# A change to a kernel

A Trainium2 kernel in raw Bass. Each change is traced through the code before it is run; then its result is given, and at the end why.

## The inputs

The reference program's inputs, by name, type and shape:

~~~text
L0_attn_x: float32 [8, 512, 512]
L0_attn_Wq: float32 [512, 1024]
L0_attn_Wk: float32 [512, 256]
L0_attn_Wv: float32 [512, 256]
L0_attn_Wo: float32 [1024, 512]
L0_attn_lambda_q1: float32 [32]
L0_attn_lambda_k1: float32 [32]
L0_attn_lambda_q2: float32 [32]
L0_attn_lambda_k2: float32 [32]
L0_attn_gn_w: float32 [1024]
L0_attn_gn_b: float32 [1024]
L0_ffn_gate_w: float32 [8, 512]
L0_ffn_w_gate: float32 [8, 512, 352]
L0_ffn_w_up: float32 [8, 512, 352]
L0_ffn_w_down: float32 [8, 352, 512]
~~~

## The kernel

This version passes the check below. Parts that the changes do not touch are left out, as marked.

~~~python
from contextlib import ExitStack
import math
import numpy as np
import concourse.bass as bass
from concourse import mybir
F32 = mybir.dt.float32
F32R = mybir.dt.float32r
BF16 = mybir.dt.bfloat16
I32 = mybir.dt.int32
U32 = mybir.dt.uint32
ALU = mybir.AluOpType
ACT = mybir.ActivationFunctionType
AX = mybir.AxisListType.X
P = 128
B, T, D = 8, 512, 512
H, KV, DH = 16, 4, 32
HD = 2 * DH
RK = H // KV
NT = T // P
DC = D // P
FC = H * HD // P
E, TOPK, I = 8, 2, 352
N = B * T
R = N + P
MT = (TOPK * N + E * (P - 1)) // P + 1
# ... lines 26 to 31 stand in the diff
UNITS = [(0, (0, 1)), (0, (2, 3)), (1, (0, 1)), (1, (2, 3))] + [(i, (h,)) for i in (2, 3) for h in range(RK)]
NU = len(UNITS)
UB = NU * KV
assert UB % 6 == 0
LAG_T, LAG_V = 3, 4
SEQ = [("q", 2), ("q", 3), ("k", 1), ("q", 4), ("q", 5), ("q", 6), ("q", 7), ("k", 0), ("q", 0), ("q", 1), ("v", 0), ("v", 1)]
PER = len(SEQ)
NGRP = PER - 2
HEAD = [("k", 0), ("q", 0), ("q", 1), ("v", 0), ("v", 1)]
LEAD = len(HEAD)
STARTS = {0: 0, 4: 1, 8: 2, 12: 3, 16: 4, 24: 5, 27: 6, 33: 7, 36: 8, 39: 9, 42: 10, 44: 11}
THIS_BATCH = 7
GROUP_COUNT = 64
X_ROUND, X_LOW = 31, 32
# ... lines 46 to 59 left out
def layer_kernel(nc, x, xT_d, wT_d, wv_d, wo_d, lam_d, gnw_d, gnb_d, gate_d, wg_d, wu_d, wd_d,
                 rope_d, ident_d, identb_d, maskb_d, tri_d, avg_d, small_d, plan_d, out):
    x1_dram = nc.dram_tensor("x1_rows", [N, D], F32, kind="Internal").ap()
    xs_dram = nc.dram_tensor("expert_in_rows", [E * R, D], F32, kind="Internal").ap()
    ys_dram = nc.dram_tensor("expert_out_rows", [MT * P, D], F32, kind="Internal").ap()
    wsplit_dram = nc.dram_tensor("wqk_split", [P, NGRP, DC, 2, P], F32, kind="Internal").ap()
    parts_dram = nc.dram_tensor("parts_rows", [2, 2, P, T], F32, kind="Internal").ap()
    xint_dram = nc.dram_tensor("xT_rows", [P, B, DC, T], F32, kind="Internal").ap()
    with ExitStack() as keep:
        def sbk(name, shape, dt=F32):
            return keep.enter_context(nc.sbuf_tensor(name, shape, dt))
        ident = sbk("ident", [P, P])
        ones = sbk("ones", [P, P])
        slots = sbk("slots", [P, N // P, TOPK], U32)
        wts = sbk("wts", [P, N // P, TOPK])
# ... lines 75 to 80 stand in the diff
                        ident, ones, slots, wts, msum)
# ... lines 82 to 100 stand in the diff
                    ident, ones, slots, wts, msum):
    with ExitStack() as ctx:
        def sb(name, shape, dt=F32):
            return ctx.enter_context(nc.sbuf_tensor(name, shape, dt))
        def pb(name, shape, dt=F32):
            return ctx.enter_context(nc.psum_tensor(name, shape, dt))
        def sem(name):
            return ctx.enter_context(nc.semaphore(name))
        wqk = [sb(f"wqk{r}", [P, DC, 2, P], F32R) for r in range(2)]
        wv = sb("wv", [P, DC, 2, KV * HD], F32R)
        wo = sb("wo", [P, FC, D])
        gate = sb("gate", [P, DC, E])
        rope_t = sb("rope_t", [P, 4, T])
        identb = sb("identb", [P, P], BF16)
# ... lines 115 to 126 left out
        xh = sb("xh", [P, DC, T], F32R)
        xl = sb("xl", [P, DC, T], F32R)
        turned = sb("turned", [P, T])
        swapped = sb("swapped", [P, T])
        parts = [sb(f"parts{r}", [P, 2, T], F32R) for r in range(2)]
# ... lines 132 to 155 left out
        x1 = sb("x1", [P, NT, D])
# ... lines 157 to 173 left out
        S = [pb(f"S{r}", [P, 1024]) for r in range(2)]
        PTp = pb("PTp", [P, 512])
        O = pb("O", [P, RK, HD])
# ... lines 177 to 230 left out
        block = ctx.enter_context(nc.Block())
        waited = sem("waited")
        def apart(e):
            e.sem_inc(waited, 1)
        def at_least(e, s, v):
            if not isinstance(v, int) or v > 0:
                e.wait_ge(s, v)
        raw_flat = [w[:].rearrange("p a b -> p (a b)") for w in (ctxT, ctxn)]
        GW = DC * P
        def raw_group(i):
            w = raw_flat[i // 8][:, (i % 8) * GW:(i % 8 + 1) * GW]
            return w.rearrange("p (c f) -> p c f", c=DC)
        raw_v = raw_flat[1][:, 4 * GW:4 * GW + DC * KV * HD].rearrange("p (c f) -> p c f", c=DC)
        in_qT = [qT[1][:, 2 * i:2 * i + 2, :].rearrange("p a t -> p (a t)").rearrange("p (c s f) -> p c s f", c=DC, s=2)
                 for i in range(4)]
        in_kT = [kT[i].rearrange("p a t -> p (a t)").rearrange("p (c s f) -> p c s f", c=DC, s=2) for i in (2, 3)]
        HOME = {("k", 0): in_kT[0], ("q", 0): in_kT[1], ("q", 1): in_qT[0], ("q", 2): wqk[0][:], ("q", 3): wqk[1][:],
                ("k", 1): in_qT[1], ("q", 4): in_qT[2], ("q", 5): in_qT[3], ("q", 6): in_kT[0], ("q", 7): in_kT[1]}
        WORDER = [("k", 0), ("q", 0), ("q", 1), "v"] + SEQ[:7]
        RAW = [g for g in WORDER if g != "v"]
# ... lines 251 to 254 left out
        def half(b, idx):
# ... lines 256 to 289 left out
        def _(sp):
# ... lines 291 to 302 left out
            def spread(kind, j, n, r2, total, free):
                for side, done in ((0, hi_done), (1, lo_done)):
                    sp.wait_ge(done, n + 1)
                    apart(sp)
                    sp.dma_start(parts_dram[r2, side], parts[r2][:, side, :].bitcast(F32)).then_inc(parts_out[r2], 16)
# ... lines 308 to 311 left out
                for k in range(4):
                    here = slice(k * DH, (k + 1) * DH)
# ... lines 314 to 343 left out
            def body(b, first, last):
                for idx, (kind, j) in enumerate(SEQ[:NGRP]):
# ... lines 346 to 351 left out
                    if idx == 6 and not last:
                        if first:
                            sp.wait_ge(xint_in, 16 * (B - 1))
                        sp.dma_start(xl[:].bitcast(F32), xint_dram[:, b + 1]).then_inc(xT_in, 16)
# ... lines 356 to 368 left out
        def _(pool):
# ... lines 370 to 374 left out
            def rope(n, fill, kind):
                sin = rope_t[:, 1 if kind == "q" else 3, :]
                pool.wait_ge(prep_out, fill)
                nc.gpsimd.tensor_tensor(swapped[:], swapped[:], sin, ALU.mult).then_inc(rope_step, 1)
                pool.wait_ge(rope_step, n + 1)
                nc.gpsimd.tensor_tensor(turned[:], turned[:], swapped[:], ALU.add).then_inc(rope_done, 1)
            def low_part(n, r2):
                pool.wait_ge(hi_done, n + 1)
                nc.gpsimd.tensor_tensor(parts[r2][:, 1, :], turned[:], parts[r2][:, 0, :].bitcast(F32),
                                        ALU.subtract).then_inc(lo_done, 1)
            idx = sb("idx", [P, NT, TOPK], U32)
            idx_copied = sem("idx_copied")
            def take_slots(b):
                pool.wait_ge(slots_ready, b + 1)
                apart(pool)
                nc.gpsimd.tensor_copy(idx[:], slots[:, bass.ds(b * NT, NT), :]).then_inc(idx_copied, 1)
# ... lines 391 to 438 left out
        def _(pe):
            def fill_part(kind, j, part, w, count):
                if part == 0:
                    at_least(pe, prep_out, count - 1)
                if kind == "v":
                    here = slice((2 * j + part) * P, (2 * j + part + 1) * P)
                    o = prep[:, part * KV * HD:(part + 1) * KV * HD]
                    for c in range(DC):
                        nc.tensor.matmul(o, xh[:, c, here], wv[:, c, 0, :], start=(c == 0), stop=False)
                        nc.tensor.matmul(o, xh[:, c, here], wv[:, c, 1, :], start=False, stop=False)
                        mm = nc.tensor.matmul(o, xl[:, c, here], wv[:, c, 0, :], start=False, stop=(c == DC - 1))
                else:
                    for c in range(2 * part, 2 * part + 2):
                        nc.tensor.matmul(prep[:], w[:, c, 0, :], xh[:, c, :], start=(c == 0), stop=False)
                        nc.tensor.matmul(prep[:], w[:, c, 0, :], xl[:, c, :], start=False, stop=False)
                        mm = nc.tensor.matmul(prep[:], w[:, c, 1, :], xh[:, c, :], start=False, stop=(c == DC - 1))
                if part == 1:
                    mm.then_inc(prep_full, 1)
            def scores(b, s, u, kv):
                i, heads = UNITS[s % NU]
                if s % NU == 0:
                    idx = (-1, 1, 4, 6)[kv]
                    for k in (idx, idx - 1):
                        pe.wait_ge(stacked[half(b, k)], stack_total(b, k))
                at_least(pe, exp_done, u - 1)
                slot, w = (256, 256) if i < 2 else (512, P * (i + 1))
                for a, h in enumerate(heads):
                    for c in range(2):
# ... lines 467 to 469 left out
                        mm = nc.tensor.matmul(S[s % 2][:, o + i * P:o + (i + 1) * P], identb[:], maskb[:],
                                              start=False, stop=True)
                mm.then_inc(scores_ready, 1)
            def transposes(sl, u):
# ... lines 474 to 476 left out
                for a in range(len(heads)):
                    for j in range(i + 1):
                        o = (a * (i + 1) + j) * P
                        mm = nc.tensor.transpose(PTp[:, o:o + P], mixed[sl % 3][:, a * 256 + j * P:a * 256 + (j + 1) * P],
                                                 ident[:])
                mm.then_inc(pT_full, 1)
            def values(sl, u):
# ... lines 484 to 490 left out
                for a, h in enumerate(heads):
                    for j in range(i + 1):
                        o = (a * (i + 1) + j) * P
                        mm = nc.tensor.matmul(O[:, h, :], probsT[sl % 2][:, o:o + P], vals[kv][:, j, :],
                                              start=(j == 0), stop=(j == i))
                mm.then_inc(ctx_full, 1)
# ... lines 497 to 504 left out
            def tail_task(b, task):
                kind = task[0]
                if kind == "ctxT":
# ... lines 508 to 511 left out
                    for i in range(NT):
                        mm = nc.tensor.transpose(tail[:, i * P:(i + 1) * P], ctxn[:, i, c * P:(c + 1) * P], ident[:])
                    mm.then_inc(tail_full, 1)
# ... lines 515 to 519 left out
                elif kind == "oproj":
# ... lines 521 to 524 left out
                    for c in range(2 * q, 2 * q + 2):
                        mm = nc.tensor.matmul(tail[:], ctxT[:, c, i * P:(i + 1) * P], wo[:, c, :],
                                              start=(c == 0), stop=(c == FC - 1))
                    if q == 3:
                        mm.then_inc(tail_full, 1)
                elif kind == "xT":
# ... lines 531 to 533 left out
                    for c in range(DC):
                        mm = nc.tensor.transpose(tail[:, c * P:(c + 1) * P], x1[:, i, c * P:(c + 1) * P], ident[:])
                    mm.then_inc(tail_full, 1)
                elif kind == "logits":
                    if task[2] == 0:
                        tail_bank_free(pe, b, "logits", 0)
                    for i in range(2 * task[2], 2 * task[2] + 2):
                        for c in range(DC):
                            mm = nc.tensor.matmul(tail[:, i * E:(i + 1) * E], ctxT[:, i, c * P:(c + 1) * P],
                                                  gate[:, c, :], start=(c == 0), stop=(c == DC - 1))
                    if task[2] == 1:
                        mm.then_inc(tail_full, 1)
                else:
                    pe.wait_ge(member_ready, b + 1)
                    tail_bank_free(pe, b, *task)
                    for i in range(NT):
# ... lines 550 to 553 left out
                        mm = nc.tensor.matmul(o, tri[:], member[:, i, :], start=False, stop=True)
                    mm.then_inc(tail_full, 1)
# ... lines 556 to 593 left out
        def _(act):
# ... lines 595 to 599 left out
            def exps(s, u):
# ... lines 601 to 604 left out
                slot, w = (256 if i < 2 else 512), P * (i + 1)
# ... lines 606 to 612 left out
            def take_probsT(sl, u):
# ... lines 614 to 617 left out
                nc.scalar.activation(probsT[sl % 2][:, 0:w], PTp[:, 0:w], ACT.Copy).then_inc(pT_out, 1)
            def tail_task(b, task):
                kind = task[0]
                if kind == "ctxT":
                    c = task[1]
                    act.wait_ge(tail_full, tail_count(b, *task))
                    nc.scalar.activation(ctxT[:, c, :], tail[:], ACT.Copy).then_inc(tail_act, 1)
                elif kind == "xT":
                    act.wait_ge(tail_full, tail_count(b, *task))
                    nc.scalar.activation(ctxT[:, task[1], :], tail[:], ACT.Copy).then_inc(tail_act, 1)
# ... lines 628 to 636 left out
            def round_x(b, src):
                act.wait_ge(xT_in, 16 * (b + 1))
                nc.scalar.activation(xh[:], src, ACT.Copy).then_inc(xh_ready, 1)
# ... lines 640 to 664 left out
            for i, g in enumerate(WORDER):
                act.wait_ge(wraw_in[(0, 1, 1, 2)[i] if i < 4 else 3], 16 * ((1, 2, 2, 1)[i] if i < 4 else 7))
                if g == "v":
                    nc.scalar.activation(wv[:, :, 0, :], raw_v, ACT.Copy).then_inc(wh_ready, 1)
# ... lines 669 to 672 left out
                nc.scalar.activation(HOME[g][:, :, 0, :], raw_group(RAW.index(g)), ACT.Copy).then_inc(wh_ready, 1)
# ... lines 674 to 679 left out
        def _(dve):
# ... lines 681 to 686 left out
            def high_part(n, r2, total):
# ... lines 688 to 690 left out
                nc.vector.tensor_copy(parts[r2][:, 0, :], turned[:]).then_inc(hi_done, 1)
            def maxes(s, u):
                i, heads = UNITS[s % NU]
                dve.wait_ge(scores_ready, u + 1)
                slot, w, k = (256 if i < 2 else 512), P * (i + 1), 2 * len(heads)
# ... lines 696 to 704 left out
            def ratios(sl, u):
# ... lines 706 to 710 left out
                nc.vector.scalar_tensor_tensor(out=rr[:, i, h0:h0 + nh], in0=L[:, i, 0, h0:h0 + nh],
                                               scalar=neg_lam[:, 0:1], in1=Q[:, i, 1, h0:h0 + nh],
                                               op0=ALU.mult, op1=ALU.mult).then_inc(rho_step, 1)
            def mix(sl, u):
                i, heads = UNITS[sl % NU]
                rr = rho[sl // NU % 2]
                slot, w = (256 if i < 2 else 512), P * (i + 1)
                dve.wait_ge(rho_step, u + 1)
                at_least(dve, pT_full, u - 2)
                for a, h in enumerate(heads):
                    e1 = expd[sl % 3][:, 2 * a * slot:2 * a * slot + w]
                    e2 = expd[sl % 3][:, (2 * a + 1) * slot:(2 * a + 1) * slot + w]
                    ins = nc.vector.scalar_tensor_tensor(out=mixed[sl % 3][:, a * 256:a * 256 + w], in0=e2,
                                                         scalar=rr[:, i, h:h + 1], in1=e1, op0=ALU.mult, op1=ALU.add)
                ins.then_inc(mix_ready, 1)
            def scale_out(b, sl, u):
# ... lines 727 to 733 left out
                nc.vector.tensor_tensor(ctxn[:, i, kv * RK * HD:(kv + 1) * RK * HD].rearrange("p (h d) -> p h d", h=RK),
                                        O[:], rsum[kv % 2][:, i, 0, :].unsqueeze(2).broadcast_to([P, RK, HD]),
                                        ALU.mult).then_inc(ctx_scaled, 1)
            links = [0]
            LINKS = 21
            def link(b, ins):
                links[0] += 1
                ins.then_inc(t_step, 1)
                dve.wait_ge(t_step, b * LINKS + links[0])
            def tail_work(b, what, j):
                if what == "bn":
                    dve.wait_ge(tail_act, b * len(ACT_TAIL) + j + 1)
                    ins = nc.vector.bn_stats(out=bn[:, j, :], in_=ctxT[:, j, :])
# ... lines 747 to 749 left out
                elif what == "gstats":
                    for c in range(FC):
                        ins = nc.vector.bn_aggr(st[:, c, :], bn[:, c, :])
# ... lines 753 to 755 left out
                    nc.vector.tensor_tensor(st2[:, :, 1], st2[:, :, 1], st[:, :, 1], ALU.add).then_inc(st_ready, 1)
                elif what == "gvar":
                    dve.wait_ge(tail_full, tail_count(b, "gn", 0))
                    ins = nc.vector.tensor_copy(gst[:].rearrange("p c s -> p (c s)"), tail[:, 0:2 * FC])
                    ins.then_inc(tail_dve, 1)
                    dve.wait_ge(tail_dve, b * len(DVE_TAIL) + 1)
                    link(b, nc.vector.tensor_tensor(gvar[:], gst[:, :, 0], gst[:, :, 0], ALU.mult))
                    nc.vector.tensor_tensor(gvar[:], gst[:, :, 1], gvar[:], ALU.subtract).then_inc(gvar_ready, 1)
                elif what == "gaffine":
                    dve.wait_ge(gsd_ready, b + 1)
                    link(b, nc.vector.reciprocal(grs[:], gsd[:]))
                    link(b, nc.vector.scalar_tensor_tensor(out=gsc[:], in0=grs[:], scalar=1.0 - LAMBDA_INIT, in1=gnw[:],
                                                           op0=ALU.mult, op1=ALU.mult))
                    link(b, nc.vector.tensor_tensor(gms[:], gst[:, :, 0], gsc[:], ALU.mult))
                    link(b, nc.vector.scalar_tensor_tensor(out=gbi[:], in0=gnb[:], scalar=1.0 - LAMBDA_INIT, in1=gms[:],
                                                           op0=ALU.mult, op1=ALU.subtract))
                elif what == "norm":
                    ins = nc.vector.tensor_scalar(ctxT[:, j, :], ctxT[:, j, :], gsc[:, j:j + 1], gbi[:, j:j + 1],
                                                  ALU.mult, ALU.add)
                    if j == FC - 1:
                        ins.then_inc(norm_ready, 1)
                elif what == "resid":
# ... lines 778 to 780 left out
                    nc.vector.tensor_tensor(x1[:, j, :], tail[:], x1[:, j, :], ALU.add).then_inc(tail_dve, 1)
# ... lines 782 to 784 left out
                    ins = nc.vector.bn_aggr(mv[:, j, :], bx[:, j, :])
                    if j == NT - 1:
                        ins.then_inc(mv_ready, 1)
                elif what == "ln":
# ... lines 789 to 791 left out
                    nc.vector.tensor_scalar(x1[:, j, :], x1[:, j, :], mv[:, j, 0:1], xrs[:, j:j + 1],
                                            ALU.subtract, ALU.mult).then_inc(x1_ready, 1)
                elif what == "route":
# ... lines 795 to 798 left out
                    for i in range(NT):
                        ins = nc.vector.max(top[:, i, :], lg[:, i, :])
                    link(b, ins)
                    apart(dve)
                    for i in range(NT):
                        ins = nc.vector.max_index(topi[:, i, :], top[:, i, :], lg[:, i, :])
                    link(b, ins)
                    nc.vector.tensor_tensor(dl[:], top[:, :, 1], top[:, :, 0], ALU.subtract).then_inc(dl_ready, 1)
                    link(b, nc.vector.tensor_copy(topf[:], topi[:, :, 0:2]))
                    for k in range(TOPK):
                        ins = nc.vector.tensor_tensor(pick[:, k], small[:, 0], topf[:, :, k:k + 1].broadcast_to([P, NT, E]),
                                                      ALU.is_equal)
                    link(b, ins)
                    nc.vector.tensor_tensor(member[:], pick[:, 0], pick[:, 1], ALU.add).then_inc(member_ready, 1)
                elif what == "slots":
                    dve.wait_ge(tail_full, tail_count(b, "rank", 0))
                    nc.vector.tensor_tensor(rank[:].rearrange("p i e -> p (i e)"), tail[:, 0:NT * E],
                                            small[:, 1].rearrange("p i e -> p (i e)"), ALU.add).then_inc(tail_dve, 1)
                    dve.wait_ge(tail_dve, b * len(DVE_TAIL) + DVE_TAIL.index(("rank", 0)) + 1)
                    for k in range(TOPK):
                        nc.vector.tensor_tensor(pr[:, k], rank[:], pick[:, k], ALU.mult)
                    link(b, nc.vector.tensor_reduce(msum_t[:], member[:].rearrange("p i e -> p e i"), AX, ALU.add))
                    nc.vector.tensor_tensor(msum[:], msum[:], msum_t[:], ALU.add)
                    here = bass.ds(b * NT, NT)
                    link(b, nc.vector.tensor_reduce(slotf[:].rearrange("p k i -> p (k i)"),
                                                    pr[:].rearrange("p k i e -> p (k i) e"), AX, ALU.add))
                    nc.vector.tensor_copy(slots[:, here, :], slotf[:].rearrange("p k i -> p i k")).then_inc(slots_ready, 1)
                    dve.wait_ge(ed_ready, b + 1)
                    link(b, nc.vector.tensor_scalar(ed1[:], ed[:], 1.0, None, ALU.add))
                    link(b, nc.vector.reciprocal(wts[:, here, 0], ed1[:]))
                    nc.vector.tensor_tensor(wts[:, here, 1], ed[:], wts[:, here, 0], ALU.mult)
# ... lines 830 to 840 left out
            mine[OP0 + 26] = [("slots", 0)]
            def body(b, first, last):
                links[0] = 0
                for s, kv, u in steps(b, first, last):
# ... lines 845 to 847 left out
                    for idx in fills(s, last, 3):
                        if SEQ[idx][0] != "v":
                            high_part(group_no(b, idx), half(b, idx), stack_total(b, idx) - GROUP_COUNT)
# ... lines 851 to 859 left out
                    if s == X_LOW and not last:
                        low_x(b + 1, xl[:].bitcast(F32))
# ... lines 862 to 876 left out
            def low_x(b, src):
                dve.wait_ge(xh_ready, b + 1)
                nc.vector.tensor_tensor(xl[:], src, xh[:].bitcast(F32), ALU.subtract).then_inc(xl_ready, 1)
            nc.vector.memset(ones[:], 1.0)
            nc.vector.memset(msum[:], 0.0)
            nc.vector.memset(eps_t[:], EPS).then_inc(lam_step, 1)
            low_x(0, x1[:])
            def low_w(i):
                g = WORDER[i]
                dve.wait_ge(wh_ready, i + 1)
                if g == "v":
                    raw, home = raw_v, wv[:]
                else:
                    raw, home = raw_group(RAW.index(g)), HOME[g]
                nc.vector.tensor_tensor(home[:, :, 1, :], raw, home[:, :, 0, :].bitcast(F32), ALU.subtract).then_inc(wl_ready, 1)
            for i in range(3):
                low_w(i)
            dve.wait_ge(consts_in, 16 * NCONST)
            for i in range(LEAD - 2):
                rotate(i, i + 1, HEAD[i][0])
                low_w(3 + i)
                high_part(i, i % 2, GROUP_COUNT * (i // 2))
            for i in range(6, len(WORDER)):
                low_w(i)
            lv = lam_in[:].rearrange("p (c two) d -> p c two d", two=2)
            nc.vector.tensor_tensor(lam_pr[:], lv[:, :, 0], lv[:, :, 1], ALU.mult).then_inc(lam_step, 1)
            dve.wait_ge(lam_step, 2)
            nc.vector.tensor_reduce(lam_s[:], lam_pr[:], AX, ALU.add).then_inc(lam_step, 1)
            dve.wait_ge(lam_exp, 1)
            nc.vector.scalar_tensor_tensor(out=neg_lam[:], in0=lam_e[:, 1:2], scalar=-LAMBDA_INIT, in1=lam_e[:, 0:1],
# ... lines 907 to 913 stand in the diff
        def sem(name):
            return ctx.enter_context(nc.semaphore(name))
        plan = sb("plan", [P, 2 * E + E * E + 2 * MT * E])
        zrow = sb("zrow", [P, D])
        cnt = sb("cnt", [P, E])
        padf = sb("padf", [P, E])
        padi = sb("padi", [P, E], U32)
        ni = sb("ni", [P, E], I32)
        ni2 = sb("ni2", [P, E], I32)
        nt = sb("nt", [P, E])
        gap = sb("gap", [P, E])
        sf = sb("sf", [P, N // P * TOPK])
        so = sb("so", [P, N // P * TOPK])
        hop = sb("hop", [P, E - 1, N // P * TOPK])
        cp = sb("cp", [1, E, E])
        ci = sb("ci", [1, E])
        ge = sb("ge", [1, MT, E])
        gn = sb("gn", [1, MT, E])
        ek = sb("ek", [1, MT])
        sk = sb("sk", [1, MT])
# ... lines 934 to 939 stand in the diff
        chain = sem("chain")
        pad_ready = sem("pad_ready")
        padded = sem("padded")
        block = ctx.enter_context(nc.Block())
        region = plan[:, 0:E]
        incl = plan[0:1, 2 * E:2 * E + E * E].rearrange("p (a b) -> p a b", a=E)
        kio = plan[0:1, 2 * E + E * E:2 * E + E * E + MT * E].rearrange("p (k e) -> p k e", e=E)
        @block.sync
# ... lines 948 to 953 stand in the diff
        @block.gpsimd
        def _(pool):
            pool.wait_ge(pad_ready, 1)
            for e in range(E):
                nc.gpsimd.indirect_dma_start(xs_dram, bass.IndirectOffsetOnAxis(ap=padi[:, e:e + 1], axis=0),
                                             zrow[:], None).then_inc(padded, 16)
            pool.wait_ge(padded, 16 * E)
        @block.vector
        def _(dve):
            links = [0]
            def link(ins):
                links[0] += 1
                ins.then_inc(chain, 1)
                dve.wait_ge(chain, links[0])
# ... lines 968 to 971 left out
            link(nc.vector.tensor_tensor(padf[:], cnt[:], region, ALU.add))
            nc.vector.tensor_copy(padi[:], padf[:]).then_inc(pad_ready, 1)
            link(nc.vector.tensor_scalar(nt[:], cnt[:], float(P - 1), None, ALU.add))
# ... lines 975 to 977 left out
            nc.vector.tensor_copy(sf[:], slots[:].rearrange("p t k -> p (t k)"))
            link(nc.vector.tensor_scalar(gap[:], nt[:], float(P), -float(R), ALU.mult, ALU.add))
            for e in range(1, E):
                ins = nc.vector.tensor_scalar(hop[:, e - 1, :], sf[:], float(e * R), gap[:, e - 1:e], ALU.is_ge, ALU.mult)
            link(ins)
            link(nc.vector.tensor_reduce(so[:], hop[:].rearrange("p e s -> p s e"), AX, ALU.add))
            link(nc.vector.tensor_tensor(so[:], so[:], sf[:], ALU.add))
            nc.vector.tensor_copy(out_slots[:].rearrange("p t k -> p (t k)"), so[:])
            link(nc.vector.tensor_tensor(cp[:], incl, nt[0:1, :].unsqueeze(1).broadcast_to([1, E, E]), ALU.mult))
            link(nc.vector.tensor_reduce(ci[:], cp[:], AX, ALU.add))
            link(nc.vector.tensor_tensor(ge[:], kio, ci[:].unsqueeze(1).broadcast_to([1, MT, E]), ALU.is_ge))
            link(nc.vector.tensor_tensor(gn[:], ge[:], nt[0:1, :].unsqueeze(1).broadcast_to([1, MT, E]), ALU.mult))
            nc.vector.tensor_reduce(ek[:], ge[:], AX, ALU.add)
            link(nc.vector.tensor_reduce(sk[:], gn[:], AX, ALU.add))
# ... lines 992 to 1004 stand in the diff
        def pb(name, shape):
            return ctx.enter_context(nc.psum_tensor(name, shape, F32))
# ... lines 1007 to 1037 stand in the diff
                row = nc.sync.value_load(row_tab[0:1, bass.ds(k, 1)], min_val=0, max_val=(E - 1) * R + N)
                if wait:
                    sp.wait_ge(xT_full, k - 1)
# ... lines 1041 to 1075 stand in the diff
            def pair(m):
                for r in range(2):
# ... lines 1078 to 1151 stand in the diff
                    x_transpose(k + 2, r)
                    step(k, r)
            pair(0)
            with nc.tensor.Fori(1, MT // 2 - 1) as m:
                pair(m)
            step(MT - 2, 0)
# ... lines 1158 to 1195 stand in the diff
    with ExitStack() as ctx:
        def sb(name, shape, dt=F32):
            return ctx.enter_context(nc.sbuf_tensor(name, shape, dt))
        def sem(name):
            return ctx.enter_context(nc.semaphore(name))
        G = EARLY
        ya = [sb(f"ya{r}", [P, TOPK, D]) for r in range(G)]
        x_late = sb("x_late", [P, NTT - G, D])
        res = [sb(f"res{r}", [P, D]) for r in range(G)]
        idx = [sb(f"cidx{r}", [P, TOPK], U32) for r in range(G)]
        bs = [sb(f"bs{r}", [P, 6]) for r in range(G)]
        mv = [sb(f"cmv{r}", [P, 2]) for r in range(G)]
        sd = [sb(f"sd{r}", [P, 1]) for r in range(G)]
        rs = [sb(f"rs{r}", [P, 1]) for r in range(G)]
# ... lines 1210 to 1224 left out
        waited = sem("cwaited")
        def apart(e):
            e.sem_inc(waited, 1)
        block = ctx.enter_context(nc.Block())
# ... lines 1229 to 1231 left out
        def _(sp):
            with nc.sync.Fori(1, rounds) as m:
                for r in range(G):
                    t = m * G + r
                    sp.wait_ge(idx_ready, t + 1)
                    sp.dma_start(x_late[:, bass.ds(t - G, 1), :].rearrange("p a d -> p (a d)"),
                                 x1_dram[bass.ds(t * P, P), :]).then_inc(x_in[r], 16)
        @block.gpsimd
        def _(pool):
            def gather(t, r, wait):
# ... lines 1242 to 1244 left out
                nc.gpsimd.tensor_copy(idx[r][:], slots[:, bass.ds(t, 1), :].rearrange("p a k -> p (a k)")) \
# ... lines 1246 to 1248 left out
                for k in range(TOPK):
                    nc.gpsimd.indirect_dma_start(ya[r][:, k, :], None, ys_dram,
                                                 bass.IndirectOffsetOnAxis(ap=idx[r][:, k:k + 1], axis=0)) \
# ... lines 1252 to 1254 left out
            with nc.gpsimd.Fori(1, rounds) as m:
# ... lines 1256 to 1258 left out
        def _(act):
# ... lines 1260 to 1262 left out
            def normalise(t, r):
# ... lines 1264 to 1267 left out
                act.dma_start(out_f[bass.ds(t * P, P), :], res[r][:]).then_inc(stored[r], 16)
# ... lines 1269 to 1273 left out
            with nc.scalar.Fori(1, rounds) as m:
# ... lines 1275 to 1282 left out
        def _(dve):
            nc.vector.memset(eps_t[:], EPS).then_inc(eps_set, 1)
            def weights(t):
                return wts[:, bass.ds(t, 1), :].rearrange("p a k -> p (a k)")
            def add_first(m, r):
                t = m * G + r
                dve.wait_ge(gathered[r], 32 * (m + 1))
                if isinstance(m, int):
                    xr = x_early[:, r, :]
                else:
                    xr = x_late[:, bass.ds(t - G, 1), :].rearrange("p a d -> p (a d)")
                    dve.wait_ge(x_in[r], 16 * m)
                    dve.wait_ge(stored[r], 16 * m)
                nc.vector.scalar_tensor_tensor(out=res[r][:], in0=ya[r][:, 0, :], scalar=weights(t)[:, 0:1], in1=xr,
                                               op0=ALU.mult, op1=ALU.add).then_inc(first_added, 1)
            def add_second(t, r):
                dve.wait_ge(first_added, t + 1)
                nc.vector.scalar_tensor_tensor(out=res[r][:], in0=ya[r][:, 1, :], scalar=weights(t)[:, 1:2],
                                               in1=res[r][:], op0=ALU.mult, op1=ALU.add).then_inc(summed, 1)
# ... lines 1302 to 1311 left out
            def offset(t, r):
                dve.wait_ge(rs_ready, t + 1)
                nc.vector.scalar_tensor_tensor(out=nb[r][:], in0=mv[r][:, 0:1], scalar=-1.0, in1=rs[r][:],
                                               op0=ALU.mult, op1=ALU.mult).then_inc(nb_ready, 1)
            def step(m, r):
                t = m * G + r
                one, two = not isinstance(m, int) or r >= 1, not isinstance(m, int) or r >= 2
# ... lines 1319 to 1327 left out
            dve.wait_ge(x_early_in, 16 * EARLY)
            for r in range(G):
                step(0, r)
            with nc.vector.Fori(1, rounds) as m:
# ... lines 1332 to 1391 left out
~~~

## The check

Each version is built for the chip and then run in the instruction-level simulator with its race detector on. The run must end, and the outputs must be finite and agree with the reference within bounds. A version can fail by a data race, a semaphore race, a deadlock, NaN or inf, wrong values, a read of memory that it has not written, or a refusal by the build. The simulator fills memory that was never written with NaN and refuses most reads of bytes that still belong to an earlier tile.

## Change 1, to the kernel above

~~~diff
--- before.py
+++ after.py
@@ -26,6 +26,9 @@
 MT += MT % 2
 IC = [(o, min(P, I - o)) for o in range(0, I, P)]
 EARLY = 8
+SLOTS = 3
+WCOLS = DC * 2 * I + len(IC) * D
+WFULL = DC * 2 * I + 2 * D
 EPS = 1e-5
 LAMBDA_INIT = 0.8 - 0.6 * math.exp(-0.3 * 0)
 NEG = -3.0e38
@@ -75,6 +78,8 @@
         msum = sbk("msum", [P, E])
         exp_tab = sbk("exp_tab", [1, MT], I32)
         row_tab = sbk("row_tab", [1, MT], I32)
+        slot_tab = sbk("slot_tab", [1, MT], I32)
+        past_tab = sbk("past_tab", [1, E], I32)
         out_slots = sbk("out_slots", [P, N // P, TOPK], U32)
         attention_block(nc, x, xT_d, wT_d, wv_d, wo_d, lam_d, gnw_d, gnb_d, gate_d, rope_d,
                         ident_d, identb_d, maskb_d, tri_d, avg_d, small_d, x1_dram, xs_dram, wsplit_dram, parts_dram, xint_dram,
@@ -82,19 +87,21 @@
         x_early = sbk("x_early", [P, EARLY, D])
         x_early_in = keep.enter_context(nc.semaphore("x_early_in"))
         with ExitStack() as weights:
-            wgu = weights.enter_context(nc.sbuf_tensor("wgu", [P, E * DC * 2 * I], F32))
-            wd = weights.enter_context(nc.sbuf_tensor("wd", [P, E * len(IC) * D], F32))
+            w_hi = weights.enter_context(nc.sbuf_tensor("w_hi", [P, SLOTS * WCOLS], F32R))
+            w_lo = weights.enter_context(nc.sbuf_tensor("w_lo", [P, SLOTS * WCOLS], F32R))
+            w_raw = [weights.enter_context(nc.sbuf_tensor(f"w_raw{r}", [P, WCOLS], F32)) for r in range(2)]
             ew_in = [weights.enter_context(nc.semaphore(f"expert_w_in{e}")) for e in range(E)]
-            wgu_v = wgu[:].rearrange("p (e c g i) -> p e c g i", e=E, c=DC, g=2)
-            wd_v = wd[:].rearrange("p (e c d) -> p e c d", e=E, c=len(IC))
-            def load_weights(sp, e):
+            def load_weights(queue, e):
+                gu = w_raw[e % 2][:, 0:DC * 2 * I].rearrange("p (c g i) -> p c g i", c=DC, g=2)
+                dn = w_raw[e % 2][:, DC * 2 * I:WCOLS].rearrange("p (c d) -> p c d", c=len(IC))
                 for g, w in enumerate((wg_d, wu_d)):
-                    sp.dma_start(wgu_v[:, e, :, g, :], w[e].rearrange("(c p) i -> p c i", p=P)).then_inc(ew_in[e], 16)
-                sp.dma_start(wd_v[:, e, 0:2, :], wd_d[e, 0:2 * P].rearrange("(c p) d -> p c d", p=P)).then_inc(ew_in[e], 16)
-                sp.dma_start(wd_v[0:I - 2 * P, e, 2, :], wd_d[e, 2 * P:I]).then_inc(ew_in[e], 16)
+                    queue.dma_start(gu[:, :, g, :], w[e].rearrange("(c p) i -> p c i", p=P)).then_inc(ew_in[e], 16)
+                queue.dma_start(dn[:, 0:2, :], wd_d[e, 0:2 * P].rearrange("(c p) d -> p c d", p=P)).then_inc(ew_in[e], 16)
+                queue.dma_start(dn[0:I - 2 * P, 2, :], wd_d[e, 2 * P:I]).then_inc(ew_in[e], 16)
             plan_block(nc, plan_d, load_weights, xs_dram, ones, msum, slots, out_slots,
-                       exp_tab, row_tab)
-            expert_block(nc, wgu, wd, ew_in, load_weights, xs_dram, ys_dram, x1_dram, x_early, x_early_in, ident, exp_tab, row_tab)
+                       exp_tab, row_tab, slot_tab, past_tab)
+            expert_block(nc, w_hi, w_lo, w_raw, ew_in, load_weights, xs_dram, ys_dram, x1_dram, x_early, x_early_in, ident,
+                         exp_tab, row_tab, slot_tab, past_tab)
         combine_block(nc, x1_dram, ys_dram, out_slots, wts, x_early, x_early_in, out)
 def attention_block(nc, x, xT_d, wT_d, wv_d, wo_d, lam_d, gnw_d, gnb_d, gate_d, rope_d,
                     ident_d, identb_d, maskb_d, tri_d, avg_d, small_d, x1_dram, xs_dram, wsplit_dram, parts_dram, xint_dram,
@@ -907,7 +914,7 @@
                                            op0=ALU.add, op1=ALU.subtract).then_inc(lam_ready, 1)
             dve.wait_ge(lam_ready, 1)
             batches(nc.vector, body, end)
-def plan_block(nc, plan_d, load_weights, xs_dram, ones, msum, slots, out_slots, exp_tab, row_tab):
+def plan_block(nc, plan_d, load_weights, xs_dram, ones, msum, slots, out_slots, exp_tab, row_tab, slot_tab, past_tab):
     with ExitStack() as ctx:
         def sb(name, shape, dt=F32):
             return ctx.enter_context(nc.sbuf_tensor(name, shape, dt))
@@ -934,6 +941,9 @@
         live = sb("live", [1, MT])
         jk = sb("jk", [1, MT])
         rk = sb("rk", [1, MT])
+        el = sb("el", [1, MT])
+        lap = sb("lap", [1, (E - 1) // SLOTS, MT])
+        past = sb("past", [1, E])
         cps = ctx.enter_context(nc.psum_tensor("cps", [P, E], F32))
         plan_in = sem("plan_in")
         cnt_full = sem("cnt_full")
@@ -948,6 +958,7 @@
         def _(sp):
             sp.dma_start(plan[:], plan_d).then_inc(plan_in, 16)
             load_weights(sp, 0)
+            load_weights(sp, 1)
         @block.tensor
         def _(pe):
             nc.tensor.matmul(cps[:], ones[:], msum[:], start=True, stop=True).then_inc(cnt_full, 1)
@@ -992,13 +1003,23 @@
             link(nc.vector.tensor_scalar(live[:], ge[:, :, E - 1], -1.0, 1.0, ALU.mult, ALU.add))
             link(nc.vector.tensor_tensor(jk[:], kio[:, :, 0], sk[:], ALU.subtract))
             link(nc.vector.tensor_tensor(jk[:], jk[:], live[:], ALU.mult))
-            link(nc.vector.tensor_tensor(ek[:], ek[:], live[:], ALU.mult))
-            link(nc.vector.tensor_scalar(rk[:], ek[:], float(R), None, ALU.mult))
-            link(nc.vector.scalar_tensor_tensor(out=rk[:], in0=jk[:], scalar=float(P), in1=rk[:],
-                                                op0=ALU.mult, op1=ALU.add))
+            link(nc.vector.tensor_tensor(el[:], ek[:], live[:], ALU.mult))
+            link(nc.vector.tensor_scalar(rk[:], el[:], float(R), None, ALU.mult))
+            nc.vector.scalar_tensor_tensor(out=rk[:], in0=jk[:], scalar=float(P), in1=rk[:],
+                                           op0=ALU.mult, op1=ALU.add)
+            nc.vector.tensor_scalar(past[:], ci[:], 1.0, None, ALU.add)
+            link(nc.vector.tensor_scalar(ek[:], ek[:], float(E - 1), None, ALU.min))
             nc.vector.tensor_copy(exp_tab[:], ek[:])
-            link(nc.vector.tensor_copy(row_tab[:], rk[:]))
-def expert_block(nc, wgu, wd, ew_in, load_weights, xs_dram, ys_dram, x1_dram, x_early, x_early_in, ident, exp_tab, row_tab):
+            nc.vector.tensor_copy(row_tab[:], rk[:])
+            nc.vector.tensor_copy(past_tab[:], past[:])
+            for n in range((E - 1) // SLOTS):
+                ins = nc.vector.tensor_scalar(lap[:, n, :], ek[:], float(SLOTS * (n + 1)), -float(SLOTS), ALU.is_ge, ALU.mult)
+            link(ins)
+            for n in range((E - 1) // SLOTS):
+                link(nc.vector.tensor_tensor(ek[:], ek[:], lap[:, n, :], ALU.add))
+            link(nc.vector.tensor_copy(slot_tab[:], ek[:]))
+def expert_block(nc, w_hi, w_lo, w_raw, ew_in, load_weights, xs_dram, ys_dram, x1_dram, x_early, x_early_in, ident,
+                 exp_tab, row_tab, slot_tab, past_tab):
     with ExitStack() as ctx:
         def sb(name, shape, dt=F32):
             return ctx.enter_context(nc.sbuf_tensor(name, shape, dt))
@@ -1007,31 +1028,44 @@
         def sem(name):
             return ctx.enter_context(nc.semaphore(name))
         GU = 2 * I
+        LAST = I - 2 * P
         xin = [sb(f"xin{r}", [P, D]) for r in range(2)]
-        xinT = [sb(f"xinT{r}", [P, D]) for r in range(2)]
+        xT_hi = [sb(f"xT_hi{r}", [P, D], F32R) for r in range(2)]
+        xT_lo = [sb(f"xT_lo{r}", [P, D], F32R) for r in range(2)]
         sg = [sb(f"sg{r}", [P, I]) for r in range(2)]
         hid = [sb(f"hid{r}", [P, I]) for r in range(2)]
-        hidT = [sb(f"hidT{r}", [P, 3 * P]) for r in range(2)]
+        hT_hi = [sb(f"hT_hi{r}", [P, 3 * P], F32R) for r in range(2)]
+        hT_lo = [sb(f"hT_lo{r}", [P, 3 * P], F32R) for r in range(2)]
         yo = [sb(f"yo{r}", [P, D]) for r in range(2)]
         xTp = pb("xTp", [P, 512])
         G = [pb(f"G{r}", [P, 512]) for r in range(2)]
         U = [pb(f"U{r}", [P, 512]) for r in range(2)]
         hTp = pb("hTp", [P, 512])
         Y = [pb(f"Y{r}", [P, 512]) for r in range(2)]
+        w_rounded = sem("w_rounded")
         w_ready = sem("w_ready")
         rows_in = [sem(f"rows_in{r}") for r in range(2)]
         xT_full = sem("e_xT_full")
-        xT_out = sem("e_xT_out")
+        xT_rounded = sem("e_xT_rounded")
+        xT_split = sem("e_xT_split")
         g_full = sem("g_full")
         gu_full = sem("gu_full")
         silu_done = sem("silu_done")
         hid_ready = sem("hid_ready")
         hT_full = sem("hT_full")
-        hT_out = sem("hT_out")
+        hT_rounded = sem("hT_rounded")
+        hT_split = sem("hT_split")
         y_full = sem("y_full")
+        tiles_past = sem("tiles_past")
         y_out = sem("y_out")
         y_stored = [sem(f"y_stored{r}") for r in range(2)]
+        waited = sem("waited")
         block = ctx.enter_context(nc.Block())
+        def parts(e):
+            o = e % SLOTS * WCOLS
+            for rows, cols in ((P, slice(0, WFULL)), (LAST, slice(WFULL, WCOLS))):
+                here = slice(o + cols.start, o + cols.stop)
+                yield w_raw[e % 2][0:rows, cols], w_hi[0:rows, here], w_lo[0:rows, here]
         @block.sync
         def _(sp):
             def load(k, r, wait):
@@ -1041,35 +1075,39 @@
                 sp.dma_start(xin[r][:], xs_dram[bass.ds(row, P), :]).then_inc(rows_in[r], 16)
             load(0, 0, False)
             load(1, 1, False)
-            load_weights(sp, 1)
-            for m in range(1, E - 1):
+            with nc.sync.Fori(1, MT // 2 - EARLY) as m:
                 for r in range(2):
                     load(m * 2 + r, r, True)
-                load_weights(sp, m + 1)
-            with nc.sync.Fori(E - 1, E - 1 + EARLY) as m:
+            with nc.sync.Fori(MT // 2 - EARLY, MT // 2) as m:
                 for r in range(2):
                     load(m * 2 + r, r, True)
-                t = m - (E - 1)
+                t = m - (MT // 2 - EARLY)
                 sp.dma_start(x_early[:, bass.ds(t, 1), :].rearrange("p a d -> p (a d)"),
                              x1_dram[bass.ds(t * P, P), :]).then_inc(x_early_in, 16)
-            with nc.sync.Fori(E - 1 + EARLY, MT // 2) as m:
-                for r in range(2):
-                    load(m * 2 + r, r, True)
         @block.scalar
         def _(act):
             def take_xT(k, r):
                 act.wait_ge(xT_full, k + 1)
                 if not (isinstance(k, int) and k < 2):
                     act.wait_ge(gu_full, k - 1)
-                nc.scalar.activation(xinT[r][:], xTp[:], ACT.Copy).then_inc(xT_out, 1)
+                nc.scalar.activation(xT_hi[r][:], xTp[:], ACT.Copy).then_inc(xT_rounded, 1)
             def silu(k, r):
                 act.wait_ge(g_full, k + 1)
                 if not (isinstance(k, int) and k < 2):
                     act.wait_ge(hid_ready, k - 1)
                 nc.scalar.activation(sg[r][:], G[r][:, 0:I], ACT.Silu).then_inc(silu_done, 1)
+            def take_hT(k, r):
+                act.wait_ge(hT_full, k + 1)
+                if not (isinstance(k, int) and k < 2):
+                    act.wait_ge(y_full, k - 1)
+                nc.scalar.activation(hT_hi[r][:, 0:2 * P], hTp[:, 0:2 * P], ACT.Copy)
+                nc.scalar.activation(hT_hi[r][0:LAST, 2 * P:3 * P], hTp[0:LAST, 2 * P:3 * P], ACT.Copy).then_inc(hT_rounded, 1)
             def store(k, r):
                 act.wait_ge(y_out, k + 1)
                 act.dma_start(ys_dram[bass.ds(k * P, P), :], yo[r][:]).then_inc(y_stored[r], 16)
+            act.wait_ge(ew_in[0], 16 * 4)
+            for raw, hi, lo in parts(0):
+                nc.scalar.activation(hi, raw, ACT.Copy).then_inc(w_rounded, 1)
             take_xT(0, 0)
             take_xT(1, 1)
             silu(0, 0)
@@ -1078,74 +1116,99 @@
                     k = m * 2 + r
                     take_xT(k + 2, r)
                     silu(k + 1, 1 - r)
+                    take_hT(k, r)
                     store(k, r)
             pair(0)
             with nc.scalar.Fori(1, MT // 2 - 1) as m:
                 pair(m)
             silu(MT - 1, 1)
+            take_hT(MT - 2, 0)
             store(MT - 2, 0)
+            take_hT(MT - 1, 1)
             store(MT - 1, 1)
             for r in range(2):
                 act.wait_ge(y_stored[r], 16 * MT // 2)
         @block.gpsimd
         def _(pool):
-            for e in range(E):
+            for e in range(1, E):
                 pool.wait_ge(ew_in[e], 16 * 4)
+                if e >= SLOTS:
+                    past = nc.gpsimd.value_load(past_tab[0:1, e - SLOTS:e - SLOTS + 1], min_val=1, max_val=MT + 1)
+                    pool.wait_ge(tiles_past, past)
+                    pool.sem_inc(waited, 1)
+                for raw, hi, lo in parts(e):
+                    ins = nc.gpsimd.tensor_copy(hi, raw)
+                ins.then_inc(w_rounded, 1)
+                pool.wait_ge(w_rounded, 2 + 2 * e - 1)
+                for raw, hi, lo in parts(e):
+                    ins = nc.gpsimd.tensor_tensor(lo, raw, hi.bitcast(F32), ALU.subtract)
+                ins.then_inc(w_rounded, 1)
+                pool.wait_ge(w_rounded, 2 + 2 * e)
+                if e == 1:
+                    pool.wait_ge(w_ready, 1)
                 pool.sem_inc(w_ready, 1)
+                if e + 1 < E:
+                    load_weights(nc.gpsimd, e + 1)
         @block.tensor
         def _(pe):
             def expert(k):
                 return nc.tensor.value_load(exp_tab[0:1, bass.ds(k, 1)], min_val=0, max_val=E - 1)
+            def slot(k):
+                return nc.tensor.value_load(slot_tab[0:1, bass.ds(k, 1)], min_val=0, max_val=SLOTS - 1)
             def x_transpose(k, r):
                 pe.wait_ge(rows_in[r], fills(k, r))
                 if not (isinstance(k, int) and k == 0):
-                    pe.wait_ge(xT_out, k)
+                    pe.wait_ge(xT_split, k)
                 for c in range(DC):
                     mm = nc.tensor.transpose(xTp[:, c * P:(c + 1) * P], xin[r][:, c * P:(c + 1) * P], ident[:])
                 mm.then_inc(xT_full, 1)
             def fills(k, r):
                 return 16 * (k // 2 + 1) if isinstance(k, int) else (k - r) * 8 + 16
-            def gate_up(k, r, half, e):
+            def gate_up(k, r, half, w):
                 if half == 0:
-                    pe.wait_ge(w_ready, e + 1)
-                    pe.wait_ge(xT_out, k + 1)
+                    pe.wait_ge(w_ready, expert(k) + 1)
+                    pe.wait_ge(xT_split, k + 1)
                     if not (isinstance(k, int) and k < 2):
                         pe.wait_ge(hid_ready, k - 1)
                 ps = (G, U)[half][r]
                 for c in range(DC):
-                    mm = nc.tensor.matmul(ps[:, 0:I], xinT[r][:, c * P:(c + 1) * P],
-                                          wgu[:, bass.ds(e * (DC * GU) + (c * GU + half * I), I)],
-                                          start=(c == 0), stop=(c == DC - 1))
+                    here = bass.ds(w * WCOLS + (c * GU + half * I), I)
+                    xh, xl = (t[r][:, c * P:(c + 1) * P] for t in (xT_hi, xT_lo))
+                    nc.tensor.matmul(ps[:, 0:I], xh, w_hi[:, here], start=(c == 0), stop=False)
+                    nc.tensor.matmul(ps[:, 0:I], xh, w_lo[:, here], start=False, stop=False)
+                    mm = nc.tensor.matmul(ps[:, 0:I], xl, w_hi[:, here], start=False, stop=(c == DC - 1))
                 mm.then_inc((g_full, gu_full)[half], 1)
             def h_transpose(k, r):
                 pe.wait_ge(hid_ready, k + 1)
                 if not (isinstance(k, int) and k == 0):
-                    pe.wait_ge(hT_out, k)
+                    pe.wait_ge(hT_split, k)
                 for n, (o, w) in enumerate(IC):
                     mm = nc.tensor.transpose(hTp[0:w, n * P:(n + 1) * P], hid[r][:, o:o + w], ident[:])
                 mm.then_inc(hT_full, 1)
-            def down(k, r, e):
-                pe.wait_ge(hT_out, k + 1)
+            def down(k, r, w):
+                pe.wait_ge(hT_split, k + 1)
                 if not (isinstance(k, int) and k < 2):
                     pe.wait_ge(y_out, k - 1)
-                for n, (o, w) in enumerate(IC):
-                    mm = nc.tensor.matmul(Y[r][:], hidT[r][0:w, n * P:(n + 1) * P],
-                                          wd[0:w, bass.ds(e * (len(IC) * D) + n * D, D)],
-                                          start=(n == 0), stop=(n == len(IC) - 1))
+                for n, (o, rows) in enumerate(IC):
+                    here = bass.ds(w * WCOLS + (DC * GU + n * D), D)
+                    hh, hl = (t[r][0:rows, n * P:(n + 1) * P] for t in (hT_hi, hT_lo))
+                    nc.tensor.matmul(Y[r][:], hh, w_hi[0:rows, here], start=(n == 0), stop=False)
+                    nc.tensor.matmul(Y[r][:], hh, w_lo[0:rows, here], start=False, stop=False)
+                    mm = nc.tensor.matmul(Y[r][:], hl, w_hi[0:rows, here], start=False, stop=(n == len(IC) - 1))
                 mm.then_inc(y_full, 1)
             def step(k, r, last=False):
                 if not last:
-                    e1 = expert(k + 1)
-                    gate_up(k + 1, 1 - r, 0, e1)
+                    w1 = slot(k + 1)
+                    gate_up(k + 1, 1 - r, 0, w1)
                 h_transpose(k, r)
                 if not last:
-                    gate_up(k + 1, 1 - r, 1, e1)
-                down(k, r, expert(k))
+                    gate_up(k + 1, 1 - r, 1, w1)
+                down(k, r, slot(k))
             x_transpose(0, 0)
             x_transpose(1, 1)
-            e0 = expert(0)
-            gate_up(0, 0, 0, e0)
-            gate_up(0, 0, 1, e0)
+            w0 = slot(0)
+            gate_up(0, 0, 0, w0)
+            gate_up(0, 0, 1, w0)
             def pair(m):
                 for r in range(2):
                     k = m * 2 + r
@@ -1158,38 +1221,49 @@
             step(MT - 1, 1, last=True)
         @block.vector
         def _(dve):
+            def split_xT(k, r):
+                dve.wait_ge(xT_rounded, k + 1)
+                nc.vector.tensor_tensor(xT_lo[r][:], xTp[:], xT_hi[r][:].bitcast(F32), ALU.subtract).then_inc(xT_split, 1)
             def hidden(k, r):
                 dve.wait_ge(silu_done, k + 1)
                 dve.wait_ge(gu_full, k + 1)
                 if not (isinstance(k, int) and k < 2):
                     dve.wait_ge(hT_full, k - 1)
                 nc.vector.tensor_tensor(hid[r][:], U[r][:, 0:I], sg[r][:], ALU.mult).then_inc(hid_ready, 1)
-            def take_hT(k, r):
-                dve.wait_ge(hT_full, k + 1)
-                if not (isinstance(k, int) and k < 2):
-                    dve.wait_ge(y_full, k - 1)
-                nc.vector.tensor_copy(hidT[r][:, 0:2 * P], hTp[:, 0:2 * P])
-                w = I - 2 * P
-                nc.vector.tensor_copy(hidT[r][0:w, 2 * P:3 * P], hTp[0:w, 2 * P:3 * P]).then_inc(hT_out, 1)
+            def split_hT(k, r):
+                dve.wait_ge(hT_rounded, k + 1)
+                nc.vector.tensor_tensor(hT_lo[r][:, 0:2 * P], hTp[:, 0:2 * P], hT_hi[r][:, 0:2 * P].bitcast(F32), ALU.subtract)
+                there = (slice(0, LAST), slice(2 * P, 3 * P))
+                nc.vector.tensor_tensor(hT_lo[r][there], hTp[there], hT_hi[r][there].bitcast(F32), ALU.subtract) \
+                  .then_inc(hT_split, 1)
             def take_y(k, r):
                 dve.wait_ge(y_full, k + 1)
+                dve.sem_inc(tiles_past, 1)
                 if not (isinstance(k, int) and k < 2):
                     dve.wait_ge(y_stored[r], 16 * (k // 2) if isinstance(k, int) else (k - r) * 8)
                 nc.vector.tensor_copy(yo[r][:], Y[r][:]).then_inc(y_out, 1)
+            dve.sem_inc(tiles_past, 1)
+            for n, (raw, hi, lo) in enumerate(parts(0)):
+                dve.wait_ge(w_rounded, n + 1)
+                ins = nc.vector.tensor_tensor(lo, raw, hi.bitcast(F32), ALU.subtract)
+            ins.then_inc(w_ready, 1)
+            split_xT(0, 0)
+            split_xT(1, 1)
             hidden(0, 0)
-            take_hT(0, 0)
             def pair(m):
                 for r in range(2):
                     k = m * 2 + r
+                    split_xT(k + 2, r)
+                    split_hT(k, r)
                     hidden(k + 1, 1 - r)
                     take_y(k, r)
-                    take_hT(k + 1, 1 - r)
             pair(0)
             with nc.vector.Fori(1, MT // 2 - 1) as m:
                 pair(m)
+            split_hT(MT - 2, 0)
             hidden(MT - 1, 1)
             take_y(MT - 2, 0)
-            take_hT(MT - 1, 1)
+            split_hT(MT - 1, 1)
             take_y(MT - 1, 1)
 def combine_block(nc, x1_dram, ys_dram, slots, wts, x_early, x_early_in, out):
     NTT = N // P
~~~

### Trace

1. Hunks in order.
 - Constants: SLOTS 3, WCOLS = 4·704 + 3·512 = 4352, WFULL = 3840.
 - keep: new slot_tab and past_tab.
 - Weights: wgu and wd are replaced by w_hi, w_lo (three slots each) and two w_raw; `load_weights` takes a queue.
 - plan_block: sp also loads expert 1; el, lap, past; ek is clamped to 7; slot_tab and past_tab are filled.
 - expert_block buffers: hi/lo pairs of xT and hT; semaphores w_rounded, xT_rounded/xT_split, hT_rounded/hT_split, tiles_past, waited.
 - sp: row loads in two Fori loops, without weight loads.
 - act: rounds expert 0 (w_rounded +2), xT_hi, hT_hi.
 - pool: rounds and splits experts 1 to 7 and loads the next one.
 - pe: three matmuls per product, slot registers.
 - dve: low parts of expert 0, xT and hT; tiles_past.

2. Sizes. MT = 9208 // 128 + 1 = 72. w_hi and w_lo take 52224 bytes each and w_raw 34816 in all: 139264 bytes, which equals the old 90112 + 49152. The extra lows add about 7 KiB. With the block's 28160 and keep's 19 KiB or so, the sum is near 186 KB, far below the roughly 208 KiB that is usable.

3. Tables. ek counts experts whose inclusive tile count is at most k; after the min it is 0 to 7. lap has 7 // 3 = 2 rows, -3 where ek >= 3 and -3 where ek >= 6. ek = 7 gives 1 = 7 % 3; ek = 5 gives 2. lap is linked before the adds and each add is linked. Is `past` readable when it is copied to past_tab? The following `link(... ALU.min)` puts a wait after it on the in-order DVE queue. Row numbers use el, so a dead tile still reads row 0, inside the declared range.

4. Weight rows. `parts` yields all 128 partitions of columns 0 to 3839 and 96 partitions of 3840 to 4351. The loads fill exactly those, the last by `dn[0:I - 2 * P, 2, :]`. down's third chunk has rows = 96, so no unwritten row is read.

5. Slot reuse. Pool for e = 3 waits tiles_past >= ci[0] + 1. dve increments once at the start, then once after each `dve.wait_ge(y_full, k + 1)`. With ci[0] = 8, nine means y_full reached 8, so tiles 0 to 7 are through both gate_up and down. Slot 0 is then free. For e = 7 the bound is ci[4] + 1, at most 73, and dve reaches 73 in total. Could PE block its own release? gate_up(k+1) is issued before down(k), so that would need tile k+1 to lie three experts after tile k, with two empty experts between; about 1024 rows per expert make that unlikely.

6. Raw reuse. `load_weights(nc.gpsimd, e + 1)` at e = 1 overwrites w_raw[0], which act and dve read for expert 0. `pool.wait_ge(w_ready, 1)` stands before it, and dve's w_ready comes with its last low part. At e = 2 the target is w_raw[1], whose reader was pool at e = 1, closed by its wait for 4. The GpSimd queue is legal for this DMA.

7. Loop of x and h. For k = 0: PE does x_transpose(2), gate half of tile 1, h_transpose(0), up half of tile 1, down(0). act does take_xT(2) (gu_full >= 1), silu(1), take_hT(0), store(0). dve does split_xT(2), split_hT(0), hidden(1), take_y(0). down(0) needs hT_split 1, which dve reaches before hidden(1); hidden(1) needs gu_full 2, which PE issues before down(0). No cycle appears. In the middle, k = 40: xT_hi[0] for tile 42 is overwritten after gu_full >= 41, so tile 40's matmuls have ended; dve's xT_lo follows through xT_rounded. At the end split_hT(70), hidden(71), take_y(70), split_hT(71), take_y(71) match act and PE.

8. PSUM. xTp is read by act, then by dve after xT_rounded, and PE rewrites it after xT_split. hTp runs the same way with the h semaphores. Only one bank holds each group, and each product starts with start=(c == 0) and accumulates onward. Each VectorE subtract takes one PSUM input and one SBUF input, which the Trainium skill allows.

9. w_rounded. Incrementers: act, twice, for expert 0 (`nc.scalar.activation(hi, raw, ACT.Copy).then_inc(w_rounded, 1)`), and pool, twice per expert. Waiters: dve at `dve.wait_ge(w_rounded, n + 1)`, values 1 and 2, and pool at 3, 4, 5 and so on. Does anything hold pool's first increment until act's two have landed?

10. Pool at e = 1: `pool.wait_ge(ew_in[e], 16 * 4)` on ew_in[1]; e >= SLOTS is false; two tensor_copies; `ins.then_inc(w_rounded, 1)`; only then `pool.wait_ge(w_rounded, 2 + 2 * e - 1)`, which is 3. act waits on ew_in[0] alone. sp issues expert 0's loads before expert 1's, yet the Trainium skill's DMA page says completion is not FIFO per issuing engine. Even with both loads complete, act and pool run as independent processors. So pool's hi increment is unordered with act's.

11. Consequence. If pool adds first, w_rounded is 1 and dve's wait for 1 passes while act's hi of expert 0 is still unwritten; dve then subtracts stale w_hi. If act adds one and pool one, dve's wait for 2 passes before act's second piece. The durations are near each other: act needs about 0.19 + 3.2 µs and then a short piece, pool about 4352 elements at 1.2 GHz near line rate, so act's second increment and pool's first can come close.

12. Does another line close this? The wait for w_ready at e = 1 comes after both pool increments and guards only w_ready. Pool's own wait for 3 is sound, since act's two plus pool's one are all needed. dve's waits for 1 and 2 have no such exactness. They remain open.

13. w_ready for contrast: dve makes it 1, and pool adds at e = 1 only after waiting for 1, so PE's wait for expert + 1 has one meaning. tiles_past has dve alone, and the split semaphores have one engine each.

14. Weighing. Buffers, slots, tables and the loop order hold for loads with no run of empty experts. The fault is dve's waits on w_rounded for expert 0, which act's or pool's increment can meet. The race detector should report it at the start of the expert block as a semaphore race, with the access race on w_hi as its consequence. The numbers may well come out right under the usual timing, so the forecast rests on the detector.

Verdict before the run: it fails with a semaphore race (chance of passing: 11 in 100).

### Result

The version failed with a semaphore race.

~~~text
SemaphoreRace: DVE (I-10322) waits for semaphore $173 w_rounded >= 1, which can be met by Activation (I-9038) (incremented it to 1) and also by Activation (I-9038) (incremented it to 1), Activation (I-9039) (incremented it to 3): on hardware the wait may pass after either.
~~~

## Trying a fix

Steps 9 to 12 found this fault. DVE's `w_rounded >= 1` is met by Activation I-9038 at 1, or by I-9038 and I-9039 together; the printed count of 3 needs a pool increment besides act's two. Pool's first increment must come after DVE's waits, and the existing `w_ready` wait, moved up, orders it.

~~~diff
--- before.py
+++ after.py
@@ -1133,4 +1133,6 @@
             for e in range(1, E):
                 pool.wait_ge(ew_in[e], 16 * 4)
+                if e == 1:
+                    pool.wait_ge(w_ready, 1)
                 if e >= SLOTS:
                     past = nc.gpsimd.value_load(past_tab[0:1, e - SLOTS:e - SLOTS + 1], min_val=1, max_val=MT + 1)
@@ -1145,6 +1147,4 @@
                 ins.then_inc(w_rounded, 1)
                 pool.wait_ge(w_rounded, 2 + 2 * e)
-                if e == 1:
-                    pool.wait_ge(w_ready, 1)
                 pool.sem_inc(w_ready, 1)
                 if e + 1 < E:
~~~

DVE adds to `w_ready` only after its waits for 1 and 2, so every pool increment of `w_rounded` now follows both. The totals 3 and 4 stay right, and the raw buffer of expert 0 is still free before its reload. No cycle arises, since act and DVE need nothing from pool for expert 0. The main risk is a second fault in the slot or tile chain that this early stop hid. Chance of passing: 82 in 100.

The patched version passed the check.

The pass confirms that ordering Pool behind DVE's two waits removes the report; it was not run on a chip. The patch cures the fault, but adds more order than needed: Pool's copy for expert 1 no longer overlaps the rounding of expert 0. "Pool's first increment must come after DVE's waits" is too strong, since a semaphore of Activation's own would also do, and so would holding Pool's first increment until Activation's two have landed.

## Why change 1 failed

A wait must not be satisfiable by different sets of increments that nothing orders; the rule comes from the message. A further increment is harmless to a `>=` wait when ordered after the wait or after the increments that it counted. Before the change the weights were not rounded, and Pool alone added to `w_ready`; the change lets Activation and Pool both add to `w_rounded`. A chip could be harmed: its engines synchronise only through semaphores, as the Trainium skill's page "The Big Picture" states, so Pool's increment could release DVE before Activation has written its part of `w_hi`. Not run on a chip.

The trace in hindsight. The forecast was right. Steps 9 to 11 decided it, and step 11's order of one Activation and one Pool increment before the second Activation piece agrees with the printed values.

Step 8: "each product starts with start=(c == 0)" is false for `down`, which uses `start=(n == 0)`. Its "Each VectorE subtract takes one PSUM input and one SBUF input" holds for `split_xT` and `split_hT` only: DVE's subtract for expert 0 reads `raw` and `hi`, both in SBUF.

Step 12: that the wait for `w_ready` "guards only w_ready" is false: it also holds back `load_weights(nc.gpsimd, e + 1)`, hence the overwrite of `w_raw[0]`, as step 6 says.

Step 5's dismissal of two empty experts rests on a guess about routing; the patched version keeps that order, and its pass settles it only for the inputs tested. Step 14's access race on `w_hi` was not reported.

To carry over. When a change lets two engines add to one semaphore, check for each waited value whether every increment that it does not count is ordered after the wait or after the increments that it counts. Where one is not, a semaphore for each producer, or a wait that holds the other producer back, gives the value one meaning.
